# LayerNorm, quantised Silu gate, multi-head attention and Gelu output projection

A Trainium2 kernel in raw Bass, and a series of changes to it. Each change is traced through the code, then its result is given.

The first block normalises x, transposes it, quantises it with the gate weight and writes the normalised rows, their transpose and the gate to DRAM scratch. The second block walks over NP pairs of heads with many buffers doubled by the parity z: the tensor engine computes the scores of pair n, the products for the row maxima and the v projection of pair n + 1, and the q and k projections of pair n + 2, while the scalar engine takes exponentials and copies the high parts of q and k, the vector engine reduces maxima and subtracts to get the low parts, and gpsimd sums probabilities. All side products share the one PSUM tensor `work`, whose uses in a middle section follow the list `FULL`; `work_filled` and `work_read` serialise them. `highs_ready`, `lows_ready` and `stacked` order the high and low parts and the sync engine's copies into stacked operands. The third block applies Gelu, projects with wpost, adds the normalised input, multiplies by the gate and adds x.

## The inputs

The reference program's inputs, by name, type and shape:

~~~text
L0_attn_X: float32 [4, 1024, 128]
L0_attn_Wq: float32 [128, 1024]
L0_attn_Wk: float32 [128, 1024]
L0_attn_Wv: float32 [128, 1024]
L0_attn_Wpost: float32 [1024, 128]
L0_ffn_weight: float32 [128, 128]
L0_ffn_bias: float32 [128]
~~~

## The kernel

This version passes the check below.

~~~python
from contextlib import ExitStack
import concourse.bass as bass
from concourse import mybir
def gated_attention_kernel(nc, x, wq, wk, wv, wpost, ffn_w, ffn_b, ident_in, eye8_in, out):
    F32, F32R = mybir.dt.float32, mybir.dt.float32r
    ALU, ACT, AX = mybir.AluOpType, mybir.ActivationFunctionType, mybir.AxisListType
    P = 128
    B, S, D = x.shape
    HD = wq.shape[1]
    DH = 64
    HP = HD // (2 * DH)
    NP = B * HP
    NT = B * S // P
    KT = S // P
    HALF = 512
    LN_EPS, Q_EPS, Q_MAX, QB = 1e-5, 1e-30, 7.5, 32
    xn_d = nc.dram_tensor("xn_scratch", (NT, P, D), F32, kind="Internal").ap()
    gate_d = nc.dram_tensor("gate_scratch", (NT, P, D), F32, kind="Internal").ap()
    xT_d = nc.dram_tensor("xT_scratch", (B, P, S), F32, kind="Internal").ap()
    att_d = nc.dram_tensor("att_scratch", (NP, P, S), F32, kind="Internal").ap()
    x_t = x.rearrange("b (t p) d -> p (b t) d", p=P)
    out_t = out.rearrange("b (t p) d -> p (b t) d", p=P)
    xn_t = xn_d.rearrange("t p d -> p t d")
    gate_t = gate_d.rearrange("t p d -> p t d")
    with ExitStack() as ctx:
        sb = lambda n, s, d=F32: ctx.enter_context(nc.sbuf_tensor(n, s, d))
        sem = lambda n: ctx.enter_context(nc.semaphore(n))
        X = sb("X", [P, NT, D])
        Y = sb("Y", [P, NT + 1, D])
        T1 = sb("T1", [P, NT + 1, D])
        T2 = sb("T2", [P, NT + 1, D])
        T3 = sb("T3", [P, NT + 1, D])
        xT = sb("xT", [P, NT * D])
        dT = sb("dT", [P, (NT + 1) * D])
        ident = sb("ident", [P, P])
        bias = sb("bias", [P, D])
        st = sb("st", [P, 6, NT])
        bmax = sb("bmax", [P, (NT + 1) * D // QB])
        brec = sb("brec", [P, (NT + 1) * D // QB])
        ps = ctx.enter_context(nc.psum_tensor("ps", [P, 8, HALF], F32))
        x_loaded, w_loaded, c_loaded = sem("x_loaded"), sem("w_loaded"), sem("c_loaded")
        dve_step = sem("dve_step")
        var_ready, root_ready = sem("var_ready"), sem("root_ready")
        xn_ready, quant_ready = sem("xn_ready"), sem("quant_ready")
        bank_filled, bank_read = sem("bank_filled"), sem("bank_read")
        gate_pre, gate_ready = sem("gate_pre"), sem("gate_ready")
        saved = sem("saved")
        NG = (NT + 3) // 4
        block = ctx.enter_context(nc.Block())
        @block.sync
        def _(sp):
            sp.dma_start(X[:, :, :], x_t).then_inc(x_loaded, 16)
            sp.dma_start(Y[:, NT, :], ffn_w).then_inc(w_loaded, 16)
            sp.dma_start(ident[:, :], ident_in).then_inc(c_loaded, 16)
            sp.dma_start(bias[:, :], ffn_b.rearrange("(a d) -> a d", a=1).broadcast_to([P, D])).then_inc(c_loaded, 16)
            sp.wait_ge(xn_ready, 1)
            sp.dma_start(xn_t, Y[:, 0:NT, :]).then_inc(saved, 16)
            sp.wait_ge(bank_read, NG)
            sp.dma_start(xT_d.rearrange("b p s -> p b s"),
                         xT[:, :].rearrange("p (b s) -> p b s", b=B)).then_inc(saved, 16)
            sp.wait_ge(gate_ready, NG)
            sp.dma_start(gate_t, T1[:, 0:NT, :]).then_inc(saved, 16)
            sp.wait_ge(saved, 48)
        @block.vector
        def _(dve):
            n_steps = [0]
            def chained(ins):
                n_steps[0] += 1
                ins.then_inc(dve_step, 1)
                dve.wait_ge(dve_step, n_steps[0])
            v = nc.vector
            Xc, Sq = T1[:, 0:NT, :], T2[:, 0:NT, :]
            mean, var, root, r, t = (st[:, k, :] for k in range(5))
            wide = lambda a: a.unsqueeze(2).broadcast_to([P, NT, D])
            dve.wait_ge(x_loaded, 16)
            chained(v.tensor_reduce(mean, X[:, :, :], AX.X, ALU.add))
            chained(v.tensor_scalar(mean, mean, 1.0 / D, None, ALU.mult))
            chained(v.tensor_tensor(Xc, X[:, :, :], wide(mean), ALU.subtract))
            chained(v.tensor_tensor(Sq, Xc, Xc, ALU.mult))
            chained(v.tensor_reduce(var, Sq, AX.X, ALU.add))
            v.tensor_scalar(var, var, 1.0 / D, LN_EPS, ALU.mult, ALU.add).then_inc(var_ready, 1)
            dve.wait_ge(root_ready, 1)
            chained(v.reciprocal(r, root))
            chained(v.tensor_tensor(t, r, r, ALU.mult))
            chained(v.tensor_tensor(t, t, var, ALU.mult))
            chained(v.tensor_scalar(t, t, -0.5, 1.5, ALU.mult, ALU.add))
            chained(v.tensor_tensor(r, r, t, ALU.mult))
            v.tensor_tensor(Y[:, 0:NT, :], Xc, wide(r), ALU.mult).then_inc(xn_ready, 1)
            dve.wait_ge(xn_ready, 1)
            for g in range(NG):
                dve.wait_ge(bank_filled, g + 1)
                v.tensor_copy(xT[:, g * HALF:(g + 1) * HALF], ps[:, g % 8, :]).then_inc(bank_read, 1)
            NBk = (NT + 1) * D // QB
            bl = lambda a: a.rearrange("p t (c q) -> p (t c) q", q=QB)
            sc = bmax[:, :].unsqueeze(2).broadcast_to([P, NBk, QB])
            q, s_, c = bl(T1[:, :, :]), bl(T2[:, :, :]), bl(T3[:, :, :])
            dve.wait_ge(w_loaded, 16)
            chained(v.tensor_reduce(bmax[:, :], bl(Y[:, :, :]), AX.X, ALU.max, apply_absolute_value=True))
            chained(v.tensor_scalar(bmax[:, :], bmax[:, :], 1.0 / Q_MAX, Q_EPS, ALU.mult, ALU.max))
            chained(v.reciprocal(brec[:, :], bmax[:, :]))
            chained(v.tensor_tensor(q, bl(Y[:, :, :]), brec[:, :].unsqueeze(2).broadcast_to([P, NBk, QB]), ALU.mult))
            chained(v.tensor_tensor(c, q, q, ALU.mult))
            chained(v.tensor_scalar(s_, c, 4.0, None, ALU.is_ge))
            chained(v.tensor_scalar(c, c, 16.0, 2.0, ALU.is_ge, ALU.mult))
            chained(v.tensor_tensor(s_, c, s_, ALU.add))
            chained(v.tensor_scalar(s_, s_, 1.0, 0.0625, ALU.add, ALU.mult))
            BIG = 1.5 * 2.0 ** 24
            chained(v.scalar_tensor_tensor(c, s_, BIG, q, ALU.mult, ALU.add))
            chained(v.scalar_tensor_tensor(c, s_, -BIG, c, ALU.mult, ALU.add))
            chained(v.tensor_tensor(q, q, c, ALU.subtract))
            chained(v.tensor_tensor(q, q, s_, ALU.add))
            chained(v.scalar_tensor_tensor(q, q, 0.0, s_, ALU.is_le, ALU.mult))
            chained(v.scalar_tensor_tensor(c, q, -2.0, c, ALU.mult, ALU.add))
            v.tensor_tensor(c, c, sc, ALU.mult).then_inc(quant_ready, 1)
            for g in range(NG + 1):
                dve.wait_ge(bank_filled, NG + g + 1)
                n = D if g == 0 else HALF
                at = NT * D if g == 0 else (g - 1) * HALF
                v.tensor_copy(dT[:, at:at + n], ps[:, (NG + g) % 8, 0:n]).then_inc(bank_read, 1)
            for g in range(NG):
                dve.wait_ge(c_loaded, 32)
                dve.wait_ge(bank_filled, 2 * NG + 1 + g + 1)
                v.tensor_tensor(T2[:, 4 * g:4 * g + 4, :],
                                ps[:, (2 * NG + 1 + g) % 8, :].rearrange("p (t d) -> p t d", d=D),
                                bias[:, :].unsqueeze(1).broadcast_to([P, 4, D]), ALU.add).then_inc(gate_pre, 1)
        @block.scalar
        def _(act):
            act.wait_ge(var_ready, 1)
            nc.scalar.activation(st[:, 2, :], st[:, 1, :], ACT.Sqrt).then_inc(root_ready, 1)
            for g in range(NG):
                act.wait_ge(gate_pre, g + 1)
                nc.scalar.activation(T1[:, 4 * g:4 * g + 4, :], T2[:, 4 * g:4 * g + 4, :], ACT.Silu).then_inc(gate_ready, 1)
        @block.tensor
        def _(pe):
            pe.wait_ge(c_loaded, 32)
            pe.wait_ge(xn_ready, 1)
            for g in range(NG):
                if g >= 8:
                    pe.wait_ge(bank_read, g - 7)
                for k in range(4):
                    last = nc.tensor.transpose(ps[:, g % 8, k * D:(k + 1) * D], Y[:, 4 * g + k, :], ident[:, :])
                last.then_inc(bank_filled, 1)
            pe.wait_ge(quant_ready, 1)
            for g in range(NG + 1):
                pe.wait_ge(bank_read, NG + g - 7)
                for k in range(1 if g == 0 else 4):
                    tile = NT if g == 0 else 4 * (g - 1) + k
                    last = nc.tensor.transpose(ps[:, (NG + g) % 8, k * D:(k + 1) * D], T3[:, tile, :], ident[:, :])
                last.then_inc(bank_filled, 1)
            for g in range(NG):
                pe.wait_ge(bank_read, max(2 * NG + 1 + g - 7, NG + 1 + g + 1))
                u = 2 * NG + 1 + g
                for k in range(4):
                    tile = 4 * g + k
                    last = nc.tensor.matmul(ps[:, u % 8, k * D:(k + 1) * D], dT[:, tile * D:(tile + 1) * D],
                                            dT[:, NT * D:(NT + 1) * D], start=True, stop=True)
                last.then_inc(bank_filled, 1)
    FULL = []
    for j in range(KT):
        FULL.append(("max", 0, j))
        FULL += {1: ["den"], 2: ["q"], 4: ["k"], 6: ["v"]}.get(j, [])
        FULL.append(("max", 1, j))
    FULL += [("turn", 0), ("turn", 1)]
    FIRST = ["q0", "k0", "v0", "q1", "k1"] + [("max", h, k) for k in range(KT) for h in (0, 1)] + [("turn", 0), ("turn", 1)]
    U = len(FULL)
    LAST2 = [u for u in FULL if u not in ("q", "k")]
    LAST1 = ["den"]
    def uses_before(n, use):
        if n is None:
            return FIRST.index(use)
        if type(n) is int and n == 0:
            return len(FIRST) + [u for u in FULL if u != "den"].index(use)
        base = len(FIRST) - 1
        if type(n) is not int or n < NP - 2:
            return n * U + (base + FULL.index(use))
        if n == NP - 2:
            return base + n * U + LAST2.index(use)
        if n == NP - 1:
            return base + (NP - 2) * U + len(LAST2) + LAST1.index(use)
        return base + (NP - 2) * U + len(LAST2) + len(LAST1)
    def pairs(eng, section):
        for n in (0, 1):
            section(n, n, 0)
        with eng.Fori(1, NP // 2 - 1) as i:
            for z in (0, 1):
                section(i * 2 + z, z, i)
        for n in (NP - 2, NP - 1):
            section(n, n % 2, NP // 2 - 1)
    with ExitStack() as ctx:
        sb = lambda n, s, d=F32: ctx.enter_context(nc.sbuf_tensor(n, s, d))
        sem = lambda n: ctx.enter_context(nc.semaphore(n))
        w_qk = [sb(f"w_qk{z}", [P, 2, P]) for z in (0, 1)]
        w_v = [sb(f"w_v{z}", [P, P]) for z in (0, 1)]
        xT = [sb(f"xTs{z}", [P, S]) for z in (0, 1)]
        q_hi = [[sb(f"q_hi{z}{h}", [P, S], F32R) for h in (0, 1)] for z in (0, 1)]
        k_hi = [sb(f"k_hi{z}", [P, S], F32R) for z in (0, 1)]
        q_lo, k_lo = sb("q_lo", [P, S], F32R), sb("k_lo", [P, S], F32R)
        q_hl = [[sb(f"q_hl{z}{h}", [P, S], F32R) for h in (0, 1)] for z in (0, 1)]
        q_hm = [[sb(f"q_hm{z}{h}", [P, S], F32R) for h in (0, 1)] for z in (0, 1)]
        k_hh = [[sb(f"k_hh{z}{h}", [P, S], F32R) for h in (0, 1)] for z in (0, 1)]
        k_l1 = [[sb(f"k_l1{z}{h}", [P, S], F32R) for h in (0, 1)] for z in (0, 1)]
        vals = [sb(f"vals{z}", [P, KT, P]) for z in (0, 1)]
        NPB = 4
        probs = [[sb(f"probs{h}{k}", [P, S]) for k in range(NPB)] for h in (0, 1)]
        psum_t = [sb(f"prob_sum{h}", [P, S]) for h in (0, 1)]
        raw = [sb(f"raw{z}", [P, S]) for z in (0, 1)]
        att = [sb(f"att{z}", [P, S]) for z in (0, 1)]
        inv = sb("inv_sum", [P, S])
        q_raw, k_raw = sb("q_raw", [P, S]), sb("k_raw", [P, S])
        maxes = [sb(f"maxes{h}", [P, KT]) for h in (0, 1)]
        ident = sb("ident2", [P, P])
        ones = sb("ones", [P, DH])
        neg_eye = sb("neg_eye", [KT, KT])
        work = ctx.enter_context(nc.psum_tensor("work", [P, S], F32))
        scores = [ctx.enter_context(nc.psum_tensor(f"scores{h}", [P, S], F32)) for h in (0, 1)]
        acc = ctx.enter_context(nc.psum_tensor("acc", [P, S], F32))
        consts_loaded, consts_set = sem("consts_loaded"), sem("consts_set")
        wqk_loaded = [sem(f"wqk_loaded{z}") for z in (0, 1)]
        wv_loaded = [sem(f"wv_loaded{z}") for z in (0, 1)]
        xT_loaded = [sem(f"xT_loaded{z}") for z in (0, 1)]
        stacked = [sem(f"stacked{z}") for z in (0, 1)]
        stored = [sem(f"stored{z}") for z in (0, 1)]
        work_filled, work_read = sem("work_filled"), sem("work_read")
        highs_ready, lows_ready = sem("highs_ready"), sem("lows_ready")
        scores_ready = [sem(f"scores_ready{h}") for h in (0, 1)]
        probs_ready = [sem(f"probs_ready{h}") for h in (0, 1)]
        probs_summed = [sem(f"probs_summed{h}") for h in (0, 1)]
        pv_done, acc_read = sem("pv_done"), sem("acc_read")
        inverted, normalised = sem("inverted"), sem("normalised")
        STACKS = 12
        own = [(0, DH), (DH, P)]
        other = [(DH, P), (0, DH)]
        block = ctx.enter_context(nc.Block())
        def above(eng, s, value):
            if type(value) is not int or value > 0:
                eng.wait_ge(s, value)
        @block.sync
        def _(sp):
            def load_w_qk(m, z):
                hp = m % HP
                sp.dma_start(w_qk[z][:, 0, :], wq[:, bass.ds(hp * P, P)]).then_inc(wqk_loaded[z], 16)
                sp.dma_start(w_qk[z][:, 1, :], wk[:, bass.ds(hp * P, P)]).then_inc(wqk_loaded[z], 16)
            def load_w_v_xT(m, z):
                hp = m % HP
                sp.dma_start(w_v[z][:, :], wv[:, bass.ds(hp * P, P)]).then_inc(wv_loaded[z], 16)
                sp.dma_start(xT[z][:, :], xT_d[bass.ds((m % NP) // HP, 1), :, :].rearrange("a p s -> (a p) s")).then_inc(xT_loaded[z], 16)
            def stack(z):
                for h in (0, 1):
                    (a, b), (c, d) = own[h], other[h]
                    for dst, src in ((q_hl[z][h][a:b, :], q_hi[z][h][a:b, :]), (q_hl[z][h][c:d, :], q_lo[a:b, :]),
                                     (k_hh[z][h][a:b, :], k_hi[z][a:b, :]), (k_hh[z][h][c:d, :], k_hi[z][a:b, :]),
                                     (q_hm[z][h][a:b, :], q_hi[z][h][a:b, :]), (k_l1[z][h][a:b, :], k_lo[a:b, :])):
                        sp.dma_start(dst.bitcast(F32), src.bitcast(F32)).then_inc(stacked[z], 16)
            sp.dma_start(ident[:, :], ident_in).then_inc(consts_loaded, 16)
            sp.dma_start(neg_eye[:, :], eye8_in).then_inc(consts_loaded, 16)
            for m in (0, 1):
                load_w_qk(m, m)
                load_w_v_xT(m, m)
            for m in (0, 1):
                sp.wait_ge(work_read, uses_before(None, f"k{m}") + 1)
                load_w_qk(m + 2, m)
                sp.wait_ge(highs_ready, 3 * m + 3)
                sp.wait_ge(lows_ready, 3 * m + 3)
                stack(m)
                if m == 0:
                    sp.wait_ge(work_read, uses_before(None, "v0") + 1)
                    load_w_v_xT(2, 0)
            def section(n, z, i):
                if type(n) is not int or n < NP - 4:
                    sp.wait_ge(work_read, uses_before(n, "k") + 1)
                    load_w_qk(n + 4, z)
                if type(n) is not int or n < NP - 3:
                    sp.wait_ge(work_read, uses_before(n, "v") + 1)
                    load_w_v_xT(n + 3, 1 - z)
                if type(n) is not int or n < NP - 2:
                    sp.wait_ge(highs_ready, n * 3 + 9)
                    sp.wait_ge(lows_ready, n * 3 + 9)
                    for h in (0, 1):
                        sp.wait_ge(scores_ready[h], n * KT + KT)
                    stack(z)
                if type(n) is not int or n > 0:
                    sp.wait_ge(normalised, n)
                    sp.dma_start(att_d[bass.ds(n - 1, 1), :, :].rearrange("a p s -> (a p) s"), att[1 - z][:, :]).then_inc(stored[1 - z], 16)
            pairs(sp, section)
            sp.wait_ge(normalised, NP)
            sp.dma_start(att_d[NP - 1, :, :], att[(NP - 1) % 2][:, :]).then_inc(stored[1], 16)
            for z in (0, 1):
                sp.wait_ge(stored[z], 16 * NP // 2)
            for z in (0, 1):
                sp.wait_ge(wqk_loaded[z], 32 * (NP // 2 + 1))
                sp.wait_ge(wv_loaded[z], 16 * (NP // 2 + 1 - z))
                sp.wait_ge(xT_loaded[z], 16 * (NP // 2 + 1 - z))
        @block.tensor
        def _(pe):
            mm = nc.tensor.matmul
            halves = (slice(0, HALF), slice(HALF, S))
            def fill(n, use):
                above(pe, work_read, uses_before(n, use))
            def project(n, use, m_round, zm, which):
                fill(n, use)
                pe.wait_ge(wqk_loaded[zm], m_round * 32 + 32)
                pe.wait_ge(xT_loaded[zm], m_round * 16 + 16)
                for hf in halves:
                    last = mm(work[:, hf], w_qk[zm][:, which, :], xT[zm][:, hf], start=True, stop=True)
                last.then_inc(work_filled, 1)
            def project_v(n, use, m_round, zm):
                fill(n, use)
                pe.wait_ge(wv_loaded[zm], m_round * 16 + 16)
                pe.wait_ge(xT_loaded[zm], m_round * 16 + 16)
                for t in range(KT):
                    last = mm(work[:, t * P:(t + 1) * P], xT[zm][:, t * P:(t + 1) * P], w_v[zm][:, :], start=True, stop=True)
                last.then_inc(work_filled, 1)
            def max_scores(n, h, k, zm):
                fill(n, ("max", h, k))
                for hf in halves:
                    last = mm(work[:, hf], q_hi[zm][h][:, k * P:(k + 1) * P], k_hi[zm][:, hf], start=True, stop=True)
                last.then_inc(work_filled, 1)
            def turn(n, h):
                fill(n, ("turn", h))
                mm(work[0:KT, 0:P], maxes[h][:, :], ident[:, :], start=True, stop=True).then_inc(work_filled, 1)
            def score_part(z, h, j, part):
                left, right = ((k_hh, q_hl), (k_l1, q_hm))[part]
                for hf in halves:
                    last = mm(scores[h][:, hf], left[z][h][:, j * P:(j + 1) * P], right[z][h][:, hf],
                              start=(part == 0), stop=(part == 1))
                return last
            def score(n, z, h, j):
                above(pe, probs_ready[h], n * KT + j)
                score_part(z, h, j, 0)
                score_part(z, h, j, 1).then_inc(scores_ready[h], 1)
            def first_scores(n, z, ahead1):
                for h in (0, 1):
                    above(pe, probs_ready[h], n * KT)
                    score_part(z, h, 0, 0)
                next_use = "den" if type(n) is int and n == NP - 1 else ("max", 0, 0)
                pe.wait_ge(work_read, uses_before(n, next_use))
                if ahead1:
                    pe.wait_ge(highs_ready, n * 3 + 6)
                for h in (0, 1):
                    score_part(z, h, 0, 1).then_inc(scores_ready[h], 1)
                    if ahead1:
                        max_scores(n, h, 0, 1 - z)
            def weigh(n, z, j, half):
                if half == 0:
                    for h in (0, 1):
                        pe.wait_ge(probs_ready[h], n * KT + j + 1)
                    if j == 0:
                        above(pe, acc_read, n)
                hf = halves[half]
                for h in (0, 1):
                    a, b = own[h]
                    last = mm(acc[a:b, hf], vals[z][:, j, a:b], probs[h][j % NPB][:, hf],
                              start=(j == 0), stop=(j == KT - 1), tile_position=(0, a))
                if half == 1:
                    last.then_inc(pv_done, 1)
            def sums(n):
                fill(n, "den")
                for h in (0, 1):
                    pe.wait_ge(probs_summed[h], n * (KT - 1))
                for hf in halves:
                    for h in (0, 1):
                        a, b = own[h]
                        last = mm(work[a:b, hf], ones[:, :], psum_t[h][:, hf], start=True, stop=True, tile_position=(0, a))
                last.then_inc(work_filled, 1)
            pe.wait_ge(consts_loaded, 32)
            pe.wait_ge(consts_set, 1)
            project(None, "q0", 0, 0, 0)
            project(None, "k0", 0, 0, 1)
            project_v(None, "v0", 0, 0)
            project(None, "q1", 0, 1, 0)
            project(None, "k1", 0, 1, 1)
            pe.wait_ge(highs_ready, 3)
            for k in range(KT):
                for h in (0, 1):
                    max_scores(None, h, k, 0)
            for h in (0, 1):
                turn(None, h)
            def section(n, z, i):
                is_int = type(n) is int
                ahead1 = not is_int or n < NP - 1
                ahead2 = not is_int or n < NP - 2
                pe.wait_ge(stacked[z], i * (16 * STACKS) + 16 * STACKS)
                first_scores(n, z, ahead1)
                for j in range(1, KT):
                    if ahead1:
                        max_scores(n, 0, j, 1 - z)
                    score(n, z, 0, j)
                    weigh(n, z, j - 1, 0)
                    if j == 1 and (not is_int or n > 0):
                        sums(n)
                    if ahead2 and j == 2:
                        project(n, "q", i + 1, z, 0)
                    if ahead2 and j == 4:
                        project(n, "k", i + 1, z, 1)
                    if ahead1 and j == 6:
                        project_v(n, "v", i + z, 1 - z)
                    soon = j in (1, 2, 4, 6)
                    if ahead1 and not soon:
                        max_scores(n, 1, j, 1 - z)
                    score(n, z, 1, j)
                    if ahead1 and soon:
                        max_scores(n, 1, j, 1 - z)
                    weigh(n, z, j - 1, 1)
                weigh(n, z, KT - 1, 0)
                if ahead1:
                    turn(n, 0)
                weigh(n, z, KT - 1, 1)
                if ahead1:
                    turn(n, 1)
            pairs(pe, section)
            sums(NP)
        @block.scalar
        def _(act):
            sa = nc.scalar
            def project_out(n, use, dst, lows):
                act.wait_ge(work_filled, uses_before(n, use) + 1)
                above(act, lows_ready, lows)
                sa.copy(dst[:, :], work[:, :]).then_inc(work_read, 1)
                act.wait_ge(work_read, uses_before(n, use) + 1)
            def split_q(n, use, rounds, zm, lows):
                project_out(n, use, q_raw, lows)
                above(act, stacked[zm], rounds * (16 * STACKS))
                for h in (0, 1):
                    a, b = own[h]
                    sa.copy(q_hi[zm][h][a:b, :], q_raw[a:b, :]).then_inc(highs_ready, 1)
            def split_k(n, use, zm, lows):
                project_out(n, use, k_raw, lows)
                sa.copy(k_hi[zm][:, :], k_raw[:, :]).then_inc(highs_ready, 1)
            def copy_v(n, use, zm):
                act.wait_ge(work_filled, uses_before(n, use) + 1)
                sa.copy(vals[zm][:, :, :].rearrange("p t e -> p (t e)"), work[:, :]).then_inc(work_read, 1)
            def copy_sums(n):
                act.wait_ge(work_filled, uses_before(n, "den") + 1)
                above(act, normalised, n - 1)
                sa.copy(inv[:, :], work[:, :]).then_inc(work_read, 1)
            for m in (0, 1):
                split_q(None, f"q{m}", 0, m, 3 * m - 1)
                split_k(None, f"k{m}", m, 3 * m)
                if m == 0:
                    copy_v(None, "v0", 0)
            def exps(n, z, h, j):
                act.wait_ge(scores_ready[h], n * KT + j + 1)
                above(act, pv_done, n * KT + (j - NPB + 1))
                if j >= NPB:
                    above(act, probs_summed[h], n * (KT - 1) + max(1, j - NPB))
                else:
                    above(act, probs_summed[h], n * (KT - 1) + (j + KT - NPB - (KT - 1)))
                sa.activation(probs[h][j % NPB][:, :], scores[h][:, :], ACT.Exp, scale=DH ** -0.5).then_inc(probs_ready[h], 1)
            def copy_acc(n, z, i):
                act.wait_ge(pv_done, n * KT + KT)
                above(act, normalised, n - 1)
                sa.copy(raw[z][:, :], acc[:, :]).then_inc(acc_read, 1)
            def section(n, z, i):
                is_int = type(n) is int
                ahead1 = not is_int or n < NP - 1
                ahead2 = not is_int or n < NP - 2
                for j in range(KT):
                    exps(n, z, 0, j)
                    if j == 1 and (not is_int or n > 0):
                        copy_sums(n)
                    if ahead2 and j == 2:
                        split_q(n, "q", i + 1, z, n * 3 + 5)
                    if ahead2 and j == 4:
                        split_k(n, "k", z, n * 3 + 6)
                    if ahead1 and j == 6:
                        copy_v(n, "v", 1 - z)
                    exps(n, z, 1, j)
                copy_acc(n, z, i)
            pairs(act, section)
            copy_sums(NP)
        @block.gpsimd
        def _(pool):
            pool.wait_ge(consts_set, 1)
            def section(n, z, i):
                for j in range(1, KT):
                    for h in (0, 1):
                        pool.wait_ge(probs_ready[h], n * KT + j + 1)
                        if j == 1 and (type(n) is not int or n > 0):
                            pool.wait_ge(work_filled, uses_before(n, "den") + 1)
                        if j > 1:
                            pool.wait_ge(probs_summed[h], n * (KT - 1) + (j - 1))
                        first = probs[h][0][:, :] if j == 1 else psum_t[h][:, :]
                        nc.gpsimd.tensor_tensor(psum_t[h][:, :], first, probs[h][j % NPB][:, :], ALU.add).then_inc(probs_summed[h], 1)
            pairs(pool, section)
        @block.vector
        def _(dve):
            v = nc.vector
            def low(n_highs, dst, raw_in, his, z_other, rounds_other):
                dve.wait_ge(highs_ready, n_highs)
                above(dve, stacked[z_other], rounds_other * (16 * STACKS))
                for hi, (a, b) in his:
                    v.tensor_tensor(dst[a:b, :], raw_in[a:b, :], hi[a:b, :], ALU.subtract).then_inc(lows_ready, 1)
            def maxima(n, h, k):
                dve.wait_ge(work_filled, uses_before(n, ("max", h, k)) + 1)
                v.tensor_reduce(maxes[h][:, k:k + 1], work[:, :], AX.X, ALU.max).then_inc(work_read, 1)
            def max_rows(n, h, zm):
                dve.wait_ge(work_filled, uses_before(n, ("turn", h)) + 1)
                r = other[h][0]
                v.tensor_tensor(q_hm[zm][h][r:r + KT, :].rearrange("r (k p) -> r k p", k=KT),
                                work[0:KT, 0:P].unsqueeze(1).broadcast_to([KT, KT, P]),
                                neg_eye[:, :].unsqueeze(2).broadcast_to([KT, KT, P]), ALU.mult).then_inc(work_read, 1)
            def invert(n, k):
                if k == 0:
                    dve.wait_ge(work_read, uses_before(n, "den") + 1)
                c = slice(k * P, (k + 1) * P)
                v.reciprocal(inv[:, c], inv[:, c]).then_inc(inverted, 1)
            def normalise(n, z1, stores_before):
                dve.wait_ge(inverted, n * KT)
                dve.wait_ge(acc_read, n)
                above(dve, stored[z1], stores_before * 16)
                v.tensor_tensor(att[z1][:, :], raw[z1][:, :], inv[:, :], ALU.mult).then_inc(normalised, 1)
            v.memset(ones[:, :], 1.0)
            for z in (0, 1):
                for h in (0, 1):
                    c, d = other[h]
                    v.memset(q_hi[z][h][c:d, :].bitcast(F32), 0.0)
                    v.memset(q_hm[z][h][c:d, :].bitcast(F32), 0.0)
                    last = v.memset(k_l1[z][h][c:d, :].bitcast(F32), 1.0)
            last.then_inc(consts_set, 1)
            dve.wait_ge(consts_set, 1)
            dve.wait_ge(consts_loaded, 32)
            def low_q(n_highs, zm, zo, ro, heads=(0, 1)):
                low(n_highs, q_lo, q_raw, [(q_hi[zm][h], own[h]) for h in heads], zo, ro)
            def low_k(n_highs, zm, zo, ro):
                low(n_highs, k_lo, k_raw, [(k_hi[zm], (0, P))], zo, ro)
            low_q(2, 0, 1, 0)
            low_k(3, 0, 1, 0)
            low_q(5, 1, 0, 1)
            low_k(6, 1, 0, 1)
            for k in range(KT):
                for h in (0, 1):
                    maxima(None, h, k)
            for h in (0, 1):
                max_rows(None, h, 0)
            def section(n, z, i):
                is_int = type(n) is int
                ahead1 = not is_int or n < NP - 1
                ahead2 = not is_int or n < NP - 2
                prior = not is_int or n > 0
                if ahead1:
                    maxima(n, 0, 0)
                    maxima(n, 1, 0)
                part = 0
                for j in range(1, KT):
                    if ahead1:
                        maxima(n, 0, j)
                        maxima(n, 1, j)
                    for k in range({1: 0, 3: 2, 5: 2}.get(j, 1) if prior else 0):
                        invert(n, part)
                        part += 1
                    if ahead2 and j in (3, 4):
                        low_q(n * 3 + 8, z, 1 - z, i + 1 + z, heads=(j - 3,))
                    if ahead2 and j == 6:
                        low_k(n * 3 + 9, z, 1 - z, i + 1 + z)
                if ahead1:
                    for h in (0, 1):
                        max_rows(n, h, 1 - z)
                if prior:
                    normalise(n, 1 - z, i - 1 + z)
            pairs(dve, section)
            for k in range(KT):
                invert(NP, k)
            normalise(NP, (NP - 1) % 2, NP // 2 - 1)
    with ExitStack() as ctx:
        sb = lambda n, s, d=F32: ctx.enter_context(nc.sbuf_tensor(n, s, d))
        sem = lambda n: ctx.enter_context(nc.semaphore(n))
        TC = HALF // P
        NC = NT // TC
        CPB = S // HALF
        att = [sb(f"att_in{z}", [P, HP, HALF]) for z in (0, 1)]
        gel = [sb(f"gelu{z}", [P, HP, HALF]) for z in (0, 1)]
        wp = sb("wp", [P, HP, D])
        xs, xns, gs, os = ([sb(f"{n}{z}", [P, TC, D]) for z in (0, 1)] for n in ("x_in", "xn_in", "gate_in", "res"))
        pp = [ctx.enter_context(nc.psum_tensor(f"post{z}", [P, HALF], F32)) for z in (0, 1)]
        wp_loaded = sem("wp_loaded")
        att_loaded = [sem(f"att_loaded{z}") for z in (0, 1)]
        rest_loaded = [sem(f"rest_loaded{z}") for z in (0, 1)]
        gelu_done, post_done, result_done = sem("gelu_done"), sem("post_done"), sem("result_done")
        res_step = sem("res_step")
        written = [sem(f"written{z}") for z in (0, 1)]
        block = ctx.enter_context(nc.Block())
        def chunks(eng, body):
            for c in (0, 1):
                body(c, c, 0)
            with eng.Fori(1, NC // 2) as i:
                for z in (0, 1):
                    body(i * 2 + z, z, i)
        @block.sync
        def _(sp):
            sp.dma_start(wp[:, :, :], wpost.rearrange("(h p) d -> p h d", p=P)).then_inc(wp_loaded, 16)
            def body(c, z, i):
                if type(c) is not int:
                    sp.wait_ge(gelu_done, c * 2 - 2)
                sp.dma_start(att[z][:, :, :],
                             att_d[bass.ds(i * HP, HP), :, z * HALF:(z + 1) * HALF].rearrange("h p s -> p h s")).then_inc(att_loaded[z], 16)
                if type(c) is not int:
                    sp.wait_ge(result_done, c - 1)
                for dst, src in ((xs, x_t), (xns, xn_t), (gs, gate_t)):
                    sp.dma_start(dst[z][:, :, :], src[:, bass.ds(c * TC, TC), :]).then_inc(rest_loaded[z], 16)
            chunks(sp, body)
        @block.scalar
        def _(act):
            def body(c, z, i):
                act.wait_ge(att_loaded[z], i * 16 + 16)
                if type(c) is not int:
                    act.wait_ge(post_done, c - 1)
                for k in (0, 1):
                    hs = slice(k * HP // 2, (k + 1) * HP // 2)
                    nc.scalar.activation(gel[z][:, hs, :], att[z][:, hs, :], ACT.Gelu).then_inc(gelu_done, 1)
            chunks(act, body)
        @block.tensor
        def _(pe):
            pe.wait_ge(wp_loaded, 16)
            def body(c, z, i):
                pe.wait_ge(gelu_done, c * 2 + 2)
                if type(c) is not int:
                    pe.wait_ge(result_done, c - 1)
                for t in range(TC):
                    for h in range(HP):
                        last = nc.tensor.matmul(pp[z][:, t * D:(t + 1) * D], gel[z][:, h, t * P:(t + 1) * P], wp[:, h, :],
                                                start=(h == 0), stop=(h == HP - 1))
                last.then_inc(post_done, 1)
            chunks(pe, body)
        @block.vector
        def _(dve):
            v = nc.vector
            def body(c, z, i):
                dve.wait_ge(post_done, c + 1)
                dve.wait_ge(rest_loaded[z], i * 48 + 48)
                if type(c) is not int:
                    dve.wait_ge(written[z], i * 16)
                o = os[z][:, :, :]
                v.tensor_tensor(o, pp[z][:, :].rearrange("p (t d) -> p t d", d=D), xns[z][:, :, :], ALU.add).then_inc(res_step, 1)
                dve.wait_ge(res_step, c * 2 + 1)
                v.tensor_tensor(o, o, gs[z][:, :, :], ALU.mult).then_inc(res_step, 1)
                dve.wait_ge(res_step, c * 2 + 2)
                v.tensor_tensor(o, o, xs[z][:, :, :], ALU.add).then_inc(result_done, 1)
            chunks(dve, body)
        @block.gpsimd
        def _(pool):
            def body(c, z, i):
                pool.wait_ge(result_done, c + 1)
                pool.dma_start(out_t[:, bass.ds(c * TC, TC), :], os[z][:, :, :]).then_inc(written[z], 16)
            chunks(pool, body)
            for z in (0, 1):
                pool.wait_ge(written[z], 16 * NC // 2)
_INS = ["L0_attn_X", "L0_attn_Wq", "L0_attn_Wk", "L0_attn_Wv", "L0_attn_Wpost", "L0_ffn_weight", "L0_ffn_bias"]
def kernel(**inputs):
    import numpy as np
    import concourse.bacc as bacc
    from concourse.bass_utils import run_bass_kernel_spmd
    nc = bacc.Bacc("TRN2", target_bir_lowering=False, num_devices=1)
    arrays, args = {}, []
    def add(name, a):
        arrays[name] = a
        args.append(nc.dram_tensor(name, a.shape, mybir.dt.from_np(a.dtype), kind="ExternalInput").ap())
    for name in _INS:
        add(f"in_{name}", np.ascontiguousarray(inputs[name]))
    add("identity", np.eye(128, dtype=np.float32))
    add("neg_identity", -np.eye(8, dtype=np.float32))
    out = nc.dram_tensor("out_dram", inputs["L0_attn_X"].shape, mybir.dt.float32, kind="ExternalOutput").ap()
    gated_attention_kernel(nc, *args, out)
    r = run_bass_kernel_spmd(nc, [arrays], core_ids=[0])
    return r.results[0]["out_dram"]
~~~

## The check

Each version is built for the chip and then run in the instruction-level simulator with its race detector on. The run must end, and the outputs must be finite and agree with the reference within bounds. A version can fail by a data race (a PSUM bank conflict among them), a semaphore race, a deadlock, NaN or inf, wrong values, a read of memory that it has not written, or a refusal by the build. The simulator fills memory that was never written with NaN and refuses most reads of bytes that still belong to an earlier tile.

## Change 1, to the kernel above

~~~diff
--- before.py
+++ after.py
@@ -519,8 +519,8 @@
             last.then_inc(consts_set, 1)
             dve.wait_ge(consts_set, 1)
             dve.wait_ge(consts_loaded, 32)
-            def low_q(n_highs, zm, zo, ro, heads=(0, 1)):
-                low(n_highs, q_lo, q_raw, [(q_hi[zm][h], own[h]) for h in heads], zo, ro)
+            def low_q(n_highs, zm, zo, ro):
+                low(n_highs, q_lo, q_raw, [(q_hi[zm][h], own[h]) for h in (0, 1)], zo, ro)
             def low_k(n_highs, zm, zo, ro):
                 low(n_highs, k_lo, k_raw, [(k_hi[zm], (0, P))], zo, ro)
             low_q(2, 0, 1, 0)
@@ -548,9 +548,9 @@
                     for k in range({1: 0, 3: 2, 5: 2}.get(j, 1) if prior else 0):
                         invert(n, part)
                         part += 1
-                    if ahead2 and j in (3, 4):
-                        low_q(n * 3 + 8, z, 1 - z, i + 1 + z, heads=(j - 3,))
-                    if ahead2 and j == 6:
+                    if ahead2 and j == 3:
+                        low_q(n * 3 + 8, z, 1 - z, i + 1 + z)
+                    if ahead2 and j == 5:
                         low_k(n * 3 + 9, z, 1 - z, i + 1 + z)
                 if ahead1:
                     for h in (0, 1):
~~~

The change makes low_q subtract both heads in one call at j == 3, instead of one head each at j 3 and 4, and moves low_k from j == 6 to j == 5. Two things are to be checked: whether highs_ready can reach n * 3 + 9 without any vector work queued behind low_k, and whether lows_ready still rises by three per pair in the order its waiters assume.

In a section, `split_k` runs on the scalar engine at `j == 4`. It copies `work` to `k_raw`, awaits that copy's `work_read` increment, then copies `k_hi`, whose increment brings `highs_ready` to n * 3 + 9. `FULL` puts `"k"` directly before `("max", 1, 4)`, and every `fill` waits until all earlier uses are read. Ahead of `low_k` at `j == 5` the vector engine has passed `maxima(n, 1, 5)`, so `"k"` has been read and only the `k_hi` copy remains, which awaits nothing further. The `stacked` value in `low_k` is the one `low_q` already passed at `j == 3`. No vector work behind `low_k` is needed.

`low` increments once per subtraction. `low_q` waits for n * 3 + 8, which counts both `q_hi` copies, then gives n * 3 + 7 and n * 3 + 8; `low_k` gives n * 3 + 9. The section's `split_q` and `split_k` await n * 3 + 5 and n * 3 + 6, the q and k counts of pair n + 1, and the sync engine awaits n * 3 + 9. The rise is still three per pair, q before k.

Verdict: it passes the check.

Result: the version passed the check.

## Change 2, on top of change 1

~~~diff
--- before.py
+++ after.py
@@ -260,7 +260,7 @@
                 sp.wait_ge(work_read, uses_before(None, f"k{m}") + 1)
                 load_w_qk(m + 2, m)
                 sp.wait_ge(highs_ready, 3 * m + 3)
-                sp.wait_ge(lows_ready, 3 * m + 3)
+                sp.wait_ge(lows_ready, 2 * m + 2)
                 stack(m)
                 if m == 0:
                     sp.wait_ge(work_read, uses_before(None, "v0") + 1)
@@ -274,7 +274,7 @@
                     load_w_v_xT(n + 3, 1 - z)
                 if type(n) is not int or n < NP - 2:
                     sp.wait_ge(highs_ready, n * 3 + 9)
-                    sp.wait_ge(lows_ready, n * 3 + 9)
+                    sp.wait_ge(lows_ready, n * 2 + 6)
                     for h in (0, 1):
                         sp.wait_ge(scores_ready[h], n * KT + KT)
                     stack(z)
@@ -328,18 +328,14 @@
                 above(pe, probs_ready[h], n * KT + j)
                 score_part(z, h, j, 0)
                 score_part(z, h, j, 1).then_inc(scores_ready[h], 1)
-            def first_scores(n, z, ahead1):
+            def first_scores(n, z):
                 for h in (0, 1):
                     above(pe, probs_ready[h], n * KT)
                     score_part(z, h, 0, 0)
                 next_use = "den" if type(n) is int and n == NP - 1 else ("max", 0, 0)
                 pe.wait_ge(work_read, uses_before(n, next_use))
-                if ahead1:
-                    pe.wait_ge(highs_ready, n * 3 + 6)
                 for h in (0, 1):
                     score_part(z, h, 0, 1).then_inc(scores_ready[h], 1)
-                    if ahead1:
-                        max_scores(n, h, 0, 1 - z)
             def weigh(n, z, j, half):
                 if half == 0:
                     for h in (0, 1):
@@ -380,7 +376,11 @@
                 ahead1 = not is_int or n < NP - 1
                 ahead2 = not is_int or n < NP - 2
                 pe.wait_ge(stacked[z], i * (16 * STACKS) + 16 * STACKS)
-                first_scores(n, z, ahead1)
+                first_scores(n, z)
+                if ahead1:
+                    pe.wait_ge(highs_ready, n * 3 + 6)
+                    max_scores(n, 0, 0, 1 - z)
+                    max_scores(n, 1, 0, 1 - z)
                 for j in range(1, KT):
                     if ahead1:
                         max_scores(n, 0, j, 1 - z)
@@ -394,11 +394,8 @@
                         project(n, "k", i + 1, z, 1)
                     if ahead1 and j == 6:
                         project_v(n, "v", i + z, 1 - z)
-                    soon = j in (1, 2, 4, 6)
-                    if ahead1 and not soon:
-                        max_scores(n, 1, j, 1 - z)
                     score(n, z, 1, j)
-                    if ahead1 and soon:
+                    if ahead1:
                         max_scores(n, 1, j, 1 - z)
                     weigh(n, z, j - 1, 1)
                 weigh(n, z, KT - 1, 0)
@@ -434,8 +431,8 @@
                 above(act, normalised, n - 1)
                 sa.copy(inv[:, :], work[:, :]).then_inc(work_read, 1)
             for m in (0, 1):
-                split_q(None, f"q{m}", 0, m, 3 * m - 1)
-                split_k(None, f"k{m}", m, 3 * m)
+                split_q(None, f"q{m}", 0, m, 2 * m - 1)
+                split_k(None, f"k{m}", m, 2 * m)
                 if m == 0:
                     copy_v(None, "v0", 0)
             def exps(n, z, h, j):
@@ -459,9 +456,9 @@
                     if j == 1 and (not is_int or n > 0):
                         copy_sums(n)
                     if ahead2 and j == 2:
-                        split_q(n, "q", i + 1, z, n * 3 + 5)
+                        split_q(n, "q", i + 1, z, n * 2 + 3)
                     if ahead2 and j == 4:
-                        split_k(n, "k", z, n * 3 + 6)
+                        split_k(n, "k", z, n * 2 + 4)
                     if ahead1 and j == 6:
                         copy_v(n, "v", 1 - z)
                     exps(n, z, 1, j)
@@ -489,7 +486,8 @@
                 dve.wait_ge(highs_ready, n_highs)
                 above(dve, stacked[z_other], rounds_other * (16 * STACKS))
                 for hi, (a, b) in his:
-                    v.tensor_tensor(dst[a:b, :], raw_in[a:b, :], hi[a:b, :], ALU.subtract).then_inc(lows_ready, 1)
+                    last = v.tensor_tensor(dst[a:b, :], raw_in[a:b, :], hi[a:b, :], ALU.subtract)
+                last.then_inc(lows_ready, 1)
             def maxima(n, h, k):
                 dve.wait_ge(work_filled, uses_before(n, ("max", h, k)) + 1)
                 v.tensor_reduce(maxes[h][:, k:k + 1], work[:, :], AX.X, ALU.max).then_inc(work_read, 1)
~~~

The change has low raise lows_ready once per call, rescales that semaphore's waits, and issues max_scores after the matching scores at j = 0 and, for head 1, at every later j. Two things are to be checked: whether each new lows_ready threshold implies that every subtraction its waiter depends on, both q_lo halves included, is complete, and whether the tensor engine still fills work in the order FULL lists.

`low` now increments on `last` only, so pair m gives 2m + 1 after `low_q` and 2m + 2 after `low_k`. The sync engine awaits 2 * m + 2 and n * 2 + 6, the k count of the pair it stacks. `split_q` awaits 2 * m - 1 and n * 2 + 3, and `split_k` 2 * m and n * 2 + 4: the q and k counts of the preceding pair. In `low_q` the uncounted subtraction writes `q_lo` from partition 0, the counted one from partition 64. The Trainium skill, "VectorE: DVE Perf Modes", holds an instruction whose output starts in another quadrant than the last output until every earlier one has finished. Each count therefore covers both halves.

`FULL` lists `("max", 0, j)`, then den, q, k or v at j 1, 2, 4 and 6, then `("max", 1, j)`. The loop issues `max_scores(n, 0, j, 1 - z)`, then `sums` or a projection, then `score(n, z, 1, j)`, which leaves `work` alone, then `max_scores(n, 1, j, 1 - z)`. That score awaits `probs_ready[1]` at n * KT + j, which `weigh(n, z, j - 1, 0)` already awaited. At j = 0 the two max_scores still run head 0 first. The fill order is kept without a new wait.

Verdict: it passes the check.

Result: the version passed the check.

## Change 3, to the kernel above

~~~diff
--- before.py
+++ after.py
@@ -434,8 +434,8 @@
                 above(act, normalised, n - 1)
                 sa.copy(inv[:, :], work[:, :]).then_inc(work_read, 1)
             for m in (0, 1):
-                split_q(None, f"q{m}", 0, m, 3 * m - 1)
-                split_k(None, f"k{m}", m, 3 * m)
+                split_q(None, f"q{m}", 0, m, 2 * m - 1)
+                split_k(None, f"k{m}", m, 2 * m)
                 if m == 0:
                     copy_v(None, "v0", 0)
             def exps(n, z, h, j):
~~~

The change sets the lows_ready thresholds of the scalar engine's opening split_q and split_k calls to 2 * m - 1 and 2 * m. Two things are to be checked: whether both subtractions of the first low_q have finished reading q_raw before split_q for q1 overwrites it, and whether the first low_k has finished reading k_raw before split_k for k1 overwrites it.

`low_q(2, 0, 1, 0)` issues two subtractions, each with its own `lows_ready` increment: the first reads partitions 0 to 63 of `q_raw` and gives 1, the second reads partitions 64 to 127 and gives 2. For m = 1, `split_q` now passes 2 * 1 - 1 = 1 to `project_out`, whose `sa.copy(dst[:, :], work[:, :])` rewrites all 128 partitions of `q_raw`. Its other wait is `work_filled` for q1. The tensor engine fills that use after the loads and the reads of q0, k0 and v0, all three of which are scalar engine copies, so the only vector work behind it is the opening memsets counted by `consts_set`, which precede `low_q`. Once the first subtraction is complete, the copy may start while the second still reads. The write of `q_raw` races with that read.

`low_k(3, 0, 1, 0)` gives count 3 after reading `k_raw`, while `split_k` for k1 now awaits 2 * 1 = 2, which the second q subtraction reaches. The k1 fill waits only for loads and earlier scalar copies, so `k_raw` is exposed as well. `split_q` precedes `split_k` in the loop body, so the race on `q_raw` is met first.

Verdict: it fails with a data race.

Result: the version failed with a data race.

~~~text
RaceCondition: Single-core race (core 0)
WRITE(q_raw) without proper synchronization with prior op READ(q_raw) which is DVE instruction #68, but this WRITE is only synchronized with DVE instructions through #67.
Prior Instruction I-2979 : DVE TensorTensor out=[dt.float32r@q_lo_set+65536:[[1024, 64], [1, 1024]]] in=[dt.float32@q_raw_set+65536:[[1024, 64], [1, 1024]], dt.float32r@q_hi01_set+65536:[[1024, 64], [1, 1024]]] op=AluOpType.subtract  update:S[lows_ready]++1
Current Instruction I-2035 : ACT TensorCopy wait:S[lows_ready]>=1 out=[dt.float32@q_raw_set:[[1024, 128], [1, 1024]]] in=[dt.float32@work_set:[[1024, 128], [1, 1024]]]  update:S[work_read]++1
~~~
